# A change to a kernel

A Trainium2 kernel in raw Bass. Each change is traced through the code before it is run; then its result is given, and at the end why.

## The inputs

From the reference program:

~~~python
kernel_name = 'mk_adaln_d2_jaxref_r8_0af8b9'
~~~

The reference program's inputs, by name, type and shape:

~~~text
L0_attn_x: float32 [4, 1024, 128]
L0_attn_qkv_w: float32 [128, 384]
L0_attn_qkv_b: float32 [384]
L0_attn_out_w: float32 [128, 128]
L0_attn_out_b: float32 [128]
L0_attn_proj: float32 [16, 8, 64]
L0_ffn_Wr: float32 [128, 64]
L0_ffn_br: float32 [64]
L0_ffn_Wup: float32 [64, 128, 32]
L0_ffn_bup: float32 [64, 32]
L0_ffn_Wgate: float32 [64, 128, 32]
L0_ffn_bgate: float32 [64, 32]
L0_ffn_Wdown: float32 [64, 32, 128]
L0_ffn_bdown: float32 [64, 128]
L0_c: float32 [4, 128]
L0_wmod: float32 [128, 768]
L1_attn_W_qkv: float32 [384, 128]
L1_attn_W_out: float32 [128, 128]
L1_attn_b_out: float32 [128]
L1_ffn_w_gate: float32 [352, 128]
L1_ffn_w_up: float32 [352, 128]
L1_ffn_w_down: float32 [128, 352]
L1_c: float32 [4, 128]
L1_wmod: float32 [128, 768]
~~~

## The kernel

This version passes the check below. Parts that the changes do not touch are left out, as marked.

~~~python
from contextlib import ExitStack
import concourse.bass as bass
from concourse import mybir
F32 = mybir.dt.float32
F16 = mybir.dt.float16
BF16 = mybir.dt.bfloat16
U32 = mybir.dt.uint32
ALU = mybir.AluOpType
ACT = mybir.ActivationFunctionType
AX = mybir.AxisListType
ds = bass.ds
P = 128
NB = 4
L = 1024
T = NB * L
ST = 512
NC = L // P
WS = 64.0
NH, HD, MF = 16, 8, 64
E, HH = 64, 32
GS, NG = 64, T // 64
BUDGET = NG * 16
EBLK = E * HH // P
FS = 32768.0
LN_EPS = 1e-5
FIRST = 1
I_FF = 352
NBLK = [128, 128, 96]
QW = 6 * P + I_FF
class Chain:
    def __init__(self, eng, sem, turn=None, per=0, first=0):
        self.eng, self.sem, self.turn, self.per, self.n, self.first = eng, sem, turn, per, 0, first
    def __call__(self, ins):
        self.n += 1
        ins.then_inc(self.sem, 1)
        base = 0 if self.turn is None else self.turn * self.per
        self.eng.wait_ge(self.sem, base + self.first + self.n)
    def end(self):
        assert self.turn is None or self.n == self.per, self.n
# ... lines 40 to 47 left out
def fp4_rounding(nc, step, src, n, w):
    sc, rc, xn, m = w["sc"][:, 0:n // 16], w["rc"][:, 0:n // 16], w["xn"][:, 0:n], w["m"][:, 0:n]
    step(nc.vector.tensor_reduce(sc, blocks(src), AX.X, ALU.max, apply_absolute_value=True))
# ... lines 51 to 58 left out
def fp4_quant(nc, step, src, dst, n, w):
    xn = w["xn"][:, 0:n]
# ... lines 61 to 64 left out
def program(nc, x, qkv_w, qkv_b, out_w, out_b, proj, Wr, br, Wup, bup, Wgate, bgate, Wdown, bdown,
# ... lines 66 to 70 left out
    with ctx:
        def sb(name, shape, dt=F32):
            return ctx.enter_context(nc.sbuf_tensor(name, shape, dt))
        def scoped(stage):
            taken = []
            def stand(dma=()):
                for h in taken:
                    nc.sync.sem_inc(h, 16 if h in dma else FIRST)
                nc.all_engine_barrier()
            def clear():
                nums = sorted(h.num for h in taken)
                runs = [n for n in nums if n - 1 not in nums]
                for first in runs:
                    last = next(n for n in nums if n >= first and n + 1 not in nums)
                    nc.gpsimd.sem_clear(range(first, last + 1))
                nc.all_engine_barrier()
            def sem(name):
                taken.append(stage.enter_context(nc.semaphore(name)))
                return taken[-1]
            stage.callback(clear)
            return sem, stand
        bank = [ctx.enter_context(nc.psum_tensor(f"bank{i}", [P, ST], F32)) for i in range(8)]
        XT = sb("XT", [P, T])
        Hhi, Hlo = sb("Hhi", [P, T], F16), sb("Hlo", [P, T], F16)
        ident = sb("ident", [P, P])
        mean_w = sb("mean_w", [P, P])
        centre_w = sb("centre_w", [P, P])
        eps_ln = sb("eps_ln", [P, 1])
        mod = sb("mod", [P, 2, 6, NB])
        ga_bo = sb("ga_bo", [P, 2, NB])
        gb_tile = sb("gb_tile", [P, NB, L // ST])
        Wf = [[sb(f"Wf{i}{j}", [P, NH * MF], F16) for j in "hl"] for i in "qk"]
        Wv = [sb(f"Wv{j}", [P, P], F16) for j in "hl"]
        bf = sb("bf", [P, 8, 2])
        bv = sb("bv", [P, P])
        Wo0 = sb("Wo0", [P, P])
        causal = sb("causal", [P, P])
        Wrs = [sb(f"Wrs{j}", [P, E], F16) for j in "hl"]
        brb = sb("brb", [P, E])
        RS = sb("RS", [P, T // 2])
        keys = sb("keys", [P, T // 2])
        F2 = sb("F2", [P, T], F16)
        Wu = [sb(f"Wu{j}", [P, E * HH], F16) for j in "hl"]
        Wg = [sb(f"Wg{j}", [P, E * HH], F16) for j in "hl"]
        Wd = sb("Wd", [P, EBLK, P])
        bu, bg = sb("bu", [P, EBLK]), sb("bg", [P, EBLK])
        bd = [sb(f"bd{j}", [P, P], F16) for j in "hl"]
        spread = sb("spread", [P, EBLK, P], F16)
        ones16 = sb("ones16", [P, P], F16)
        ones32 = sb("ones32", [P, P])
        W1 = [sb(f"W1{j}", [P, 3 * P], F16) for j in "hl"]
# ... lines 122 to 129 stand in the diff
            wqkT = tb("wqkT", [P, 2 * P])
            projbd = tb("projbd", [P, NH * MF])
            bqk = tb("bqk", [P, 2])
            cT = tb("cT", [P, 2, NB])
            wm = tb("wm", [P, 2, 6 * P])
            bo = tb("bo", [P, 2])
            sgn, mag = tb("sgn", [P, 2, NB]), tb("mag", [P, 2, NB])
            wr_f, bd_f = tb("wr_f", [P, E]), tb("bd_f", [P, P])
            wu_f, wg_f = tb("wu_f", [P, E * HH]), tb("wg_f", [P, E * HH])
            w1_f, wo1_f = tb("w1_f", [P, 3, P]), tb("wo1_f", [P, P])
            wq_n, wq_q = tb("wq_n", [P, QW]), tb("wq_q", [P, QW])
            work = {k: tb("prep_" + k, [P, QW]) for k in ("xn", "m")}
            work |= {k: tb("prep_" + k, [P, QW // 16]) for k in ("sc", "rc")}
# ... lines 143 to 149 stand in the diff
            s_mod = sem("prep_mod")
# ... lines 151 to 162 stand in the diff
                    step = Chain(pool, s_const)
                    nc.gpsimd.memset(projbd[:], 0.0).then_inc(s_zero, 1)
                    nc.gpsimd.memset(wq_n[:], 0.0).then_inc(s_zero, 1)
                    pool.wait_ge(s_zero, 2)
                    step(nc.gpsimd.memset(ident[:], 1.0))
                    step(nc.gpsimd.affine_select(out=ident[:], in_=ident[:], compare_op=ALU.is_equal, fill=0.0,
                                                 base=0, pattern=[[-1, P]], channel_multiplier=1))
# ... lines 170 to 172 left out
                    step(nc.gpsimd.memset(mean_w[:], 1.0 / P))
                    step(nc.gpsimd.memset(eps_ln[:], LN_EPS))
                    step(nc.gpsimd.memset(ones16[:], 1.0))
                    step(nc.gpsimd.memset(ones32[:], 1.0))
                    step(nc.gpsimd.memset(spread[:], 1.0))
                    for part in range(2):
                        v = spread[E * part:E * part + E, :, :].rearrange("p k (a c) -> p k a c", c=HH)
# ... lines 180 to 204 stand in the diff
                    load(2, s_l1, w1_f[:], W_qkv1.rearrange("(a p) d -> p a d", p=P))
                    load(2, s_l1, wo1_f[:], W_out1[:, :])
                    for i, w in enumerate((w_gate, w_up)):
                        for k, n in enumerate(NBLK):
                            load(2, s_l1, wq_n[0:n, (3 * i + k) * P:(3 * i + k + 1) * P], w[P * k:P * k + n, :])
                    load(2, s_l1, wq_n[:, 6 * P:QW], w_down[:, :])
                    load(1, s_ew, wr_f[:], Wr[:, :])
                    load(1, s_ew, brb[:], br[:].partition_broadcast(P))
                    load(1, s_ew, wu_f[:].rearrange("p (e h) -> p e h", h=HH), Wup.rearrange("e d h -> d e h"))
                    load(1, s_ew, wg_f[:].rearrange("p (e h) -> p e h", h=HH), Wgate.rearrange("e d h -> d e h"))
                    load(1, s_ew, Wd[:], Wdown.rearrange("(k a) h d -> (a h) k d", a=4))
                    load(1, s_ew, bu[:], bup.rearrange("(k a) h -> (a h) k", a=4))
# ... lines 217 to 231 stand in the diff
                    for i in range(8):
                        pe.wait_ge(s_x[i], 16)
                        pe.wait_ge(s_xtd[i % 2], i // 2)
                        for c in range(4):
                            t = nc.tensor.transpose(bank[i % 2][:, c * P:(c + 1) * P], xin[:, i, c, :], ident[:])
                        t.then_inc(s_xt[i % 2], 1)
                    pe.wait_ge(s_silu, 1)
                    for l in range(2):
                        for j in range(6):
                            n = (l * 6 + j) * NB
# ... lines 242 to 247 stand in the diff
                    pe.wait_ge(s_wqtd, 1)
                    for i in range(2):
                        for k in range(2):
                            nc.tensor.matmul(bank[4 + 2 * i + k][:, :], wqkT[:, i * P:(i + 1) * P],
                                             projbd[:, k * ST:(k + 1) * ST], start=True, stop=True).then_inc(s_wf, 1)
                    for p in range(8):
# ... lines 254 to 261 stand in the diff
                    pe.wait_ge(s_q4, 1)
                    for k, n in enumerate(NBLK):
                        for i in range(2):
                            nc.tensor.transpose(bank[5 + i][:, k * P:k * P + n],
                                                wq_q[0:n, (3 * i + k) * P:(3 * i + k + 1) * P], ident[0:n, 0:n])
                        t = nc.tensor.transpose(bank[7][0:n, k * P:(k + 1) * P],
# ... lines 268 to 270 left out
                def _(dve):
                    step = Chain(dve, s_dve)
                    dve.wait_ge(s_const, N_CONST)
                    nc.vector.tensor_tensor(centre_w[:], ident[:], mean_w[:], ALU.subtract)
                    dve.wait_ge(s_mod, 1)
                    step(nc.vector.tensor_copy(mod[:].rearrange("p l j b -> p (l j b)"), bank[2][:, 0:12 * NB]))
                    for j in (1, 4):
                        step(nc.vector.tensor_scalar(mod[:, :, j, :], mod[:, :, j, :], 1.0, None, ALU.add))
                    for j in (2, 5):
                        step(nc.vector.tensor_scalar(sgn[:], mod[:, :, j, :], 0.0, 2.0, ALU.is_ge, ALU.mult))
                        step(nc.vector.scalar_tensor_tensor(mag[:], mod[:, :, j, :], -1.0, mod[:, :, j, :], ALU.mult, ALU.max))
                        step(nc.vector.tensor_scalar(mag[:], mag[:], 0.25, None, ALU.max))
                        step(nc.vector.scalar_tensor_tensor(mod[:, :, j, :], sgn[:], 1.0, mag[:], ALU.subtract, ALU.mult))
                    for l in range(2):
                        step(nc.vector.tensor_scalar(ga_bo[:, l, :], mod[:, l, 2, :], bo[:, l:l + 1], None, ALU.mult))
                    step(nc.vector.tensor_copy(gb_tile[:], mod[:, 1, 5, :].unsqueeze(2).to_broadcast([P, NB, L // ST])))
# ... lines 287 to 289 left out
                    for i in range(2):
                        for k in range(2):
                            hi, lo = (Wf[i][j][:, k * ST:(k + 1) * ST] for j in range(2))
                            step(nc.vector.tensor_scalar(hi, bank[4 + 2 * i + k][:, :], WS, None, ALU.mult))
                            step(nc.vector.scalar_tensor_tensor(lo, bank[4 + 2 * i + k][:, :], WS, hi, ALU.mult,
                                                                ALU.subtract))
                    nc.vector.tensor_scalar(bf[:].rearrange("p a b -> p (a b)"), bank[3][:, 0:16], WS, None,
                                            ALU.mult).then_inc(s_wfd, 1)
                    def split(hi, lo, src):
# ... lines 299 to 386 stand in the diff
        while size <= SORTED_RUN:
            m = size // 2
            SORT_LOCAL.append((size, m > 1))
            while m > 1:
                SORT_LOCAL.append((m, False))
                m //= 2
            size *= 2
        def compare_exchange(dst, src, size, flip):
            a = src.rearrange("p (n k) -> p n k", k=size)
            o = dst.rearrange("p (n k) -> p n k", k=size)
# ... lines 397 to 402 left out
        class Router:
            def __init__(self, tag, tmp, sem, ps_c, ps_v):
                def tb(name, shape):
                    return [tmp.enter_context(nc.sbuf_tensor(f"{tag}_{name}{j}", shape, F32)) for j in range(2)]
                self.sq, self.xn, self.rs = (tb(n, [P, ST]) for n in ("sq", "xn", "rs"))
                self.hf = self.sq
                self.pr = tb("pr", [P, 4, E])
                self.mx, self.sm, self.rc = (tb(n, [P, 4]) for n in ("mx", "sm", "rc"))
                self.ps_c, self.ps_v = ps_c, ps_v
                self.s = {n: sem(f"{tag}_{n}") for n in (
# ... lines 413 to 416 left out
            def centre(self, pe, a, u, j):
                nc.tensor.matmul(self.ps_c[j][:, :], centre_w[:], XT[:, ds(a * L + j * ST, ST)], start=True,
                                 stop=True).then_inc(self.s["cen"], 1)
            def variance(self, pe, u, j):
                pe.wait_ge(*self.done(u, j, "sq"))
                nc.tensor.matmul(self.ps_v[j][:, :], mean_w[:], self.sq[j][:], start=True,
                                 stop=True).then_inc(self.s["var"], 1)
            def logits(self, pe, a, u, j):
                pe.wait_ge(*self.done(u, j, "ln"))
                pe.wait_ge(*self.done(u, j, "lo"))
# ... lines 427 to 436 left out
            def square(self, act, u, j):
                act.wait_ge(*self.done(u, j, "cen"))
                nc.scalar.activation(self.sq[j][:], self.ps_c[j][:, :], ACT.Square).then_inc(self.s["sq"], 1)
            def inverse_root(self, act, u):
                for j in range(2):
                    act.wait_ge(*self.done(u, j, "var"))
                    nc.scalar.activation(self.rs[j][:], self.ps_v[j][:, :], ACT.Ln,
                                         bias=eps_ln[:]).then_inc(self.s["ln"], 1)
                for j in range(2):
                    act.wait_ge(*self.done(u, j, "ln"))
                    nc.scalar.activation(self.rs[j][:], self.rs[j][:], ACT.Exp, scale=-0.5).then_inc(self.s["rs"], 1)
            def h_high(self, act, a, u, j):
                act.wait_ge(*self.done(u, j, "xn"))
                act.nop(nofuse=True)
                nc.scalar.activation(Hhi[:, ds(a * L + j * ST, ST)], self.xn[j][:], ACT.Identity,
                                     bias=mod[:, 0, 3, ds(a, 1)],
                                     scale=mod[:, 0, 4, ds(a, 1)]).then_inc(self.s["hi"], 1)
            def exponent(self, act, u, j):
                act.wait_ge(*self.done(u, j, "lg"))
                nc.scalar.activation(self.pr[j][:], self.pr[j][:], ACT.Exp).then_inc(self.s["ex"], 1)
            def take_centred(self, dve, u, j):
                dve.wait_ge(self.s["sort"], FIRST + u * len(SORT_LOCAL))
                dve.wait_ge(*self.done(u, j, "sq"))
                nc.vector.tensor_copy(self.xn[j][:], self.ps_c[j][:, :]).then_inc(self.s["xc"], 1)
            def normalise(self, dve, a, u, j):
                dve.wait_ge(*self.done(u, j, "xc"))
                dve.wait_ge(*self.done(u, j, "rs"))
                nc.vector.tensor_tensor(self.xn[j][:], self.xn[j][:], self.rs[j][:], ALU.mult).then_inc(self.s["xn"], 1)
                dve.wait_ge(*self.done(u, j, "xn"))
                nc.vector.tensor_scalar(self.hf[j][:], self.xn[j][:], mod[:, 0, 4, ds(a, 1)], mod[:, 0, 3, ds(a, 1)],
                                        ALU.mult, ALU.add).then_inc(self.s["h"], 1)
            def h_low(self, dve, a, u, j):
                own = ds(a * L + j * ST, ST)
                dve.wait_ge(*self.done(u, j, "hi"))
                dve.wait_ge(*self.done(u, j, "h"))
                nc.vector.tensor_tensor(Hlo[:, own], self.hf[j][:], Hhi[:, own], ALU.subtract).then_inc(self.s["lo"], 1)
            def less_maximum(self, dve, u, j):
# ... lines 474 to 480 left out
                nc.vector.tensor_tensor(lg[:], lg[:], self.mx[j][:].unsqueeze(2).to_broadcast([P, 4, E]),
                                        ALU.subtract).then_inc(self.s["lg"], 1)
# ... lines 483 to 494 left out
            def sort(self, dve, a, u, first, last):
                own = ds(a * SORTED_RUN, SORTED_RUN)
                for i in range(first, last):
# ... lines 498 to 501 left out
                    src = RS[:, own] if i == 0 else self.xn[(i + 1) % 2][:]
                    dst = keys[:, own] if i == len(SORT_LOCAL) - 1 else self.xn[i % 2][:]
                    compare_exchange(dst, src, *SORT_LOCAL[i]).then_inc(self.s["sort"], 1)
        def causal_attention():
            with ExitStack() as tmp:
                sem, stand = scoped(tmp)
                def tb(name, shape):
                    return tmp.enter_context(nc.sbuf_tensor("att_" + name, shape, F32))
# ... lines 510 to 519 left out
                cT = tb("cT", [P, ST])
# ... lines 521 to 528 left out
                rt = Router("att_rt", tmp, sem, (psO, psS), psF)
# ... lines 530 to 534 left out
                with nc.Block() as block:
                    @block.gpsimd
                    def _(pool):
                        step = Chain(pool, s["preset"], first=FIRST)
                        step(nc.gpsimd.memset(qblk[64:128, :, 0, :], 0.0))
                        step(nc.gpsimd.memset(qblk[0:64, :, 1, :], 0.0))
                        step(nc.gpsimd.memset(v1[:], 0.0))
                        step(nc.gpsimd.memset(v1[:, :, :, :, HD:HD + 1], 1.0))
                    @block.tensor
                    def _(pe):
                        pe.wait_ge(s["preset"], FIRST + 4)
                        def batch(b, a):
# ... lines 547 to 560 left out
                            def out_proj(sc):
                                take_psM()
                                nc.tensor.matmul(psM[:, :], Wo0[:], cT[:], start=True, stop=True).then_inc(s["Y"], 1)
                                free[0] = (s["yd"], b * 2 + sc + 1)
                            for c in range(NC):
                                sc, cc = c // 4, c % 4
                                own = slice(cc * P, cc * P + P)
                                if cc == 0:
                                    cols = ds(b * L + sc * ST, ST)
                                    for p in range(8):
# ... lines 571 to 586 left out
                                        split_mm(nc, psQ[p % 2][:, :], Wf[0][0][:, w], Wf[0][1][:, w], Hhi[:, cols],
                                                 Hlo[:, cols]).then_inc(s["f"], 1)
                                        if p > 1:
                                            pe.wait_ge(s["ka"], FIRST + n - 1)
                                        split_mm(nc, psK[p % 2][:, :], Wf[1][0][:, w], Wf[1][1][:, w], Hhi[:, cols],
                                                 Hlo[:, cols]).then_inc(s["f"], 1)
# ... lines 593 to 682 left out
                    def _(act):
                        def batch(b, a):
# ... lines 685 to 687 left out
                            def gated(sc):
# ... lines 689 to 691 left out
                                nc.scalar.activation(yt[:], psM[:, :], ACT.Identity, bias=ga_bo[:, 0, ds(b, 1)],
                                                     scale=mod[:, 0, 2, ds(b, 1)]).then_inc(s["yd"], 1)
                            for c in range(NC):
                                sc = c // 4
                                if c % 4 == 0:
                                    for p in range(8):
                                        n = b * 32 + sc * 16 + 2 * p
                                        act.wait_ge(s["f"], FIRST + n + 1)
                                        nc.scalar.activation(qblk[0:64, p, 0, :], psQ[p % 2][0:64, :], ACT.Relu,
                                                             bias=bf[0:64, p, 0:1]).then_inc(s["qa"], 1)
# ... lines 702 to 820 left out
                def tb(name, shape, dt=F32):
                    return tmp.enter_context(nc.sbuf_tensor("so_" + name, shape, dt))
# ... lines 823 to 1111 left out
                def tb(name, n, shape=[P, ST]):
                    return [tmp.enter_context(nc.sbuf_tensor(f"ex_{name}{j}", shape, F32)) for j in range(n)]
# ... lines 1114 to 1122 left out
                    def _(sp):
                        def load(t, i):
                            sp.dma_start(pg[i % 4][:], hidden[:, ds(t, 1), 2 * i:2 * i + 2, :].rearrange(
                                "p t k c -> p (t k) c")).then_inc(s_pg[i % 4], 16)
                        def buffer_used(t, i):
                            for k in (2 * i, 2 * i + 1):
                                sp.wait_ge(s_hh[k % 4], FIRST + t * 4 + k // 4 + 1)
                        for i in range(4):
                            load(0, i)
                        with sp.Fori(0, NT - 1) as t:
                            for i in range(4):
                                buffer_used(t, i)
                                load(t, i + 4)
                            for i in range(4):
                                buffer_used(t, i + 4)
                                load(t + 1, i)
                        for i in range(4):
                            buffer_used(NT - 1, i)
                            load(NT - 1, i + 4)
# ... lines 1142 to 1193 left out
        def linear_attention():
            EPS = 1e-6
            NT, CH = T // ST, ST // P
            with ExitStack() as tmp:
                sem, stand = scoped(tmp)
                def tb(name, shape):
                    return tmp.enter_context(nc.sbuf_tensor("la_" + name, shape, F32))
# ... lines 1201 to 1216 left out
                with nc.Block() as block:
                    @block.gpsimd
                    def _(pool):
                        for i in range(4):
                            nc.gpsimd.memset(vt[i][:, P:P + 1], 1.0).then_inc(s_one, 1)
# ... lines 1222 to 1248 left out
                    def _(act):
                        with act.Fori(0, NB) as b:
                            for c in range(NC):
                                i, use = c % 4, b * 2 + c // 4
                                act.wait_ge(s_kv[i], FIRST + use + 1)
                                act.wait_ge(s_acc[i], FIRST + use)
                                nc.scalar.copy(vt[i][:, 0:P], psKV[i][:, P:2 * P]).then_inc(s_v[i], 1)
                    @block.vector
                    def _(dve):
                        with dve.Fori(0, NB) as b:
                            for c in range(NC):
                                i, use = c % 4, b * 2 + c // 4
                                dve.wait_ge(s_v[i], FIRST + use + 1)
                                dve.wait_ge(s_acc[i], FIRST + use)
                                nc.vector.tensor_scalar(kt[i][:], psKV[i][:, 0:P], 0.0, WS * EPS, ALU.max,
                                                        ALU.add).then_inc(s_k[i], 1)
                                if c in (2, 6):
                                    j = c // 4
                                    dve.wait_ge(s_q[j], FIRST + b + 1)
                                    nc.vector.tensor_scalar(qT[:, ds(b * L + j * ST, ST)], psQ[j][:, :], 0.0, WS * EPS,
                                                            ALU.max, ALU.add).then_inc(s_qd[j], 1)
                            dve.wait_ge(s_acc[3], FIRST + b * 2 + 2)
                            nc.vector.tensor_copy(kv[:, ds(b, 1), :].rearrange("p b k -> p (b k)"),
                                                  psA[:, 0:P + 1]).then_inc(s_kvd, 1)
                psN, psD, psT, psO = bank[0:2], bank[2:4], bank[4:6], bank[6:8]
                with nc.Block() as block:
                    @block.tensor
                    def _(pe):
# ... lines 1277 to 1307 left out
                    def _(act):
                        for t in range(NT + 1):
                            if t < NT:
                                upto(act, s_t, t + 1)
                                upto(act, s_o, t - 1)
                                nc.scalar.copy(atT[t % 2][:], psT[t % 2][:, :]).then_inc(s_tc, 1)
                            if t > 0:
                                n, b = t - 1, (t - 1) // 2
                                upto(act, s_o, n + 1)
                                upto(act, s_x, n - 1)
                                nc.scalar.activation(ot[n % 2][:], psO[n % 2][:, :], ACT.Identity,
                                                     bias=ga_bo[:, 1, b:b + 1],
                                                     scale=mod[:, 1, 2, b:b + 1]).then_inc(s_ot, 1)
                    @block.vector
                    def _(dve):
                        for t in range(NT + 2):
                            if t < NT:
                                j = t % 2
                                upto(dve, s_nd, t + 1)
                                nc.vector.tensor_scalar(dn[j][:], psD[j][:, 0:CH], WS * WS * EPS, WS, ALU.add,
                                                        ALU.mult).then_inc(s_dn, 1)
                                upto(dve, s_dn, t + 1)
                                nc.vector.reciprocal(rd[j][:], dn[j][:]).then_inc(s_rd, 1)
                                upto(dve, s_rd, t + 1)
                                upto(dve, s_t, t - 1)
                                nc.vector.tensor_tensor(at[j][:].rearrange("p (c e) -> p c e", e=P),
                                                        psN[j][:, :].rearrange("p (c e) -> p c e", e=P),
                                                        rd[j][:].unsqueeze(2).to_broadcast([P, CH, P]),
                                                        ALU.mult).then_inc(s_at, 1)
                            if t > 1:
                                own = slice((t - 2) * ST, (t - 1) * ST)
                                upto(dve, s_ot, t - 1)
                                nc.vector.tensor_tensor(XT[:, own], XT[:, own], ot[t % 2][:], ALU.add).then_inc(s_x, 1)
        def fp4_network():
            CH = ST // P
            NT = T // ST
            with ExitStack() as tmp:
                sem, stand = scoped(tmp)
                def tb(name, shape, dt=F32):
                    return tmp.enter_context(nc.sbuf_tensor("ff_" + name, shape, dt))
# ... lines 1348 to 1357 left out
                s_hs, s_T1, s_xq, s_T2, s_e2, s_GU, s_sg, s_m, s_T3, s_e3, s_hq, s_Y, s_xo, s_T4, s_e4, s_out, s_dve = (
# ... lines 1359 to 1372 left out
                with nc.Block() as block:
                    @block.tensor
                    def _(pe):
# ... lines 1376 to 1441 left out
                    def _(act):
                        def take_h(t):
                            upto(act, s_T1, t)
                            act.nop(nofuse=True)
                            nc.scalar.copy(hs[:], H32[:, ds(t * ST, ST)]).then_inc(s_hs, 1)
# ... lines 1447 to 1450 left out
                        def silu(t, c):
                            upto(act, s_GU, t * CH + c + 1)
                            upto(act, s_m, t * CH + c - 1)
                            nc.scalar.activation(sg[c % 2][:], psG[c % 2][:, 0:I_FF], ACT.Silu).then_inc(s_sg, 1)
# ... lines 1455 to 1490 left out
                    def _(dve):
# ... lines 1492 to 1506 left out
                        def add_x(t):
                            upto(dve, s_Y, t + 1)
                            upto(dve, s_T4, t)
                            nc.vector.scalar_tensor_tensor(xo[:], psY[:, :], gate[:, ds(t, 1)], XT[:, ds(t * ST, ST)],
                                                           ALU.mult, ALU.add).then_inc(s_xo, 1)
# ... lines 1512 to 1531 left out
                        with dve.Fori(0, NT - 3) as r:
                            step = Chain(dve, s_dve, r, ROUNDING_STEPS + FP4_STEPS, FIRST + before)
                            turn(r + 1, True, True, True)
                            step.end()
                        step = Chain(dve, s_dve, first=FIRST + before + (NT - 3) * (ROUNDING_STEPS + FP4_STEPS))
# ... lines 1537 to 1540 left out
                    def _(pool):
                        with pool.Fori(0, NT) as t:
                            xn, n = work_h["xn"], CH * I_FF
                            pool.wait_ge(s_round, FIRST + t + 1)
                            nc.gpsimd.tensor_tensor(xn[:], xn[:], work_h["m"][:], ALU.subtract).then_inc(s_grid, 1)
                            pool.wait_ge(s_grid, FIRST + t + 1)
                            pool.wait_ge(s_T3, FIRST + t * 3)
                            nc.gpsimd.tensor_tensor(blocks(hq[:]), blocks(xn[:]), by_block(work_h["sc"][:]),
                                                    ALU.mult).then_inc(s_hq, 1)
                    @block.sync
                    def _(sp):
                        with sp.Fori(0, NT) as t:
# ... lines 1553 to 1559 stand in the diff
        layer_norm("ln2", 1, 0)
        linear_attention()
        H32 = sb("H32", [P, T])
        layer_norm("ln3", 1, 3, H32)
        fp4_network()
_INS = ['L0_attn_x', 'L0_attn_qkv_w', 'L0_attn_qkv_b', 'L0_attn_out_w', 'L0_attn_out_b', 'L0_attn_proj',
# ... lines 1566 to 1568 left out
_OUTS = [((NB, L, P), 'float32')]
def kernel(**inputs):
# ... lines 1571 to 1580 left out
    for i, (shape, dtype) in enumerate(_OUTS):
# ... lines 1582 to 1586 left out
~~~

## The check

Each version is built for the chip and then run in the instruction-level simulator with its race detector on. The run must end, and the outputs must be finite and agree with the reference within bounds. A version can fail by a data race, a semaphore race, a deadlock, NaN or inf, wrong values, a read of memory that it has not written, or a refusal by the build. The simulator fills memory that was never written with NaN and refuses most reads of bytes that still belong to an earlier tile.

## Change 1, to the kernel above

~~~diff
--- before.py
+++ after.py
@@ -122,8 +122,84 @@
         Wo1 = sb("Wo1", [P, P])
         wgT, wuT = sb("wgT", [P, I_FF]), sb("wuT", [P, I_FF])
         wdT = sb("wdT", [P, 3, P])
+        def layer_norm_steps(tag, tmp, sem, l, j0, h32=None):
+            NJ = 4
+            def tb(name, dt=F32):
+                return [tmp.enter_context(nc.sbuf_tensor(f"{tag}_{name}{j}", [P, ST], dt)) for j in range(NJ)]
+            sq, rs, xn = tb("sq"), tb("rs"), tb("xn")
+            hf = tb("hf") if h32 is None else None
+            cen, var = bank[0:4], bank[4:8]
+            s_cen, s_sq, s_var, s_ln, s_rs, s_xn, s_h, s_hi, s_lo = (
+                sem(f"{tag}_{n}") for n in ("cen", "sq", "var", "ln", "rs", "xn", "h", "hi", "lo"))
+            cols = lambda t, j: ds(t * NJ * ST + j * ST, ST)
+            def on_pe(pe):
+                with pe.Fori(0, NB // 2) as t:
+                    for j in range(NJ):
+                        pe.wait_ge(s_xn, FIRST + t * NJ)
+                        nc.tensor.matmul(cen[j][:, :], centre_w[:], XT[:, cols(t, j)], start=True,
+                                         stop=True).then_inc(s_cen, 1)
+                    for j in range(NJ):
+                        pe.wait_ge(s_sq, FIRST + t * NJ + j + 1)
+                        pe.wait_ge(s_ln, FIRST + t * NJ)
+                        nc.tensor.matmul(var[j][:, :], mean_w[:], sq[j][:], start=True,
+                                         stop=True).then_inc(s_var, 1)
+            def on_act(act):
+                with act.Fori(0, NB // 2) as t:
+                    for j in range(NJ):
+                        act.wait_ge(s_cen, FIRST + t * NJ + j + 1)
+                        nc.scalar.activation(sq[j][:], cen[j][:, :], ACT.Square).then_inc(s_sq, 1)
+                    for j in range(NJ):
+                        act.wait_ge(s_var, FIRST + t * NJ + j + 1)
+                        act.wait_ge(s_xn, FIRST + t * NJ)
+                        nc.scalar.activation(rs[j][:], var[j][:, :], ACT.Ln, bias=eps_ln[:]).then_inc(s_ln, 1)
+                    for j in range(NJ):
+                        act.wait_ge(s_ln, FIRST + t * NJ + j + 1)
+                        nc.scalar.activation(rs[j][:], rs[j][:], ACT.Exp, scale=-0.5).then_inc(s_rs, 1)
+                    for j in range(NJ):
+                        b = t * 2 + j // 2
+                        act.wait_ge(s_xn, FIRST + t * NJ + j + 1)
+                        dst = Hhi if h32 is None else h32
+                        act.nop(nofuse=True)
+                        nc.scalar.activation(dst[:, cols(t, j)], xn[j][:], ACT.Identity,
+                                             bias=mod[:, l, j0, ds(b, 1)],
+                                             scale=mod[:, l, j0 + 1, ds(b, 1)]).then_inc(s_hi, 1)
+            def on_dve(dve):
+                with dve.Fori(0, NB // 2) as t:
+                    for j in range(NJ):
+                        b = t * 2 + j // 2
+                        dve.wait_ge(s_rs, FIRST + t * NJ + j + 1)
+                        dve.wait_ge(s_hi, FIRST + t * NJ)
+                        nc.vector.tensor_tensor(xn[j][:], cen[j][:, :], rs[j][:], ALU.mult).then_inc(s_xn, 1)
+                        if h32 is None:
+                            dve.wait_ge(s_xn, FIRST + t * NJ + j + 1)
+                            dve.wait_ge(s_lo, FIRST + t * NJ)
+                            nc.vector.tensor_scalar(hf[j][:], xn[j][:], mod[:, l, j0 + 1, ds(b, 1)],
+                                                    mod[:, l, j0, ds(b, 1)], ALU.mult, ALU.add).then_inc(s_h, 1)
+                    if h32 is None:
+                        for j in range(NJ):
+                            dve.wait_ge(s_hi, FIRST + t * NJ + j + 1)
+                            dve.wait_ge(s_h, FIRST + t * NJ + j + 1)
+                            nc.vector.tensor_tensor(Hlo[:, cols(t, j)], hf[j][:], Hhi[:, cols(t, j)],
+                                                    ALU.subtract).then_inc(s_lo, 1)
+            return on_pe, on_act, on_dve
+        def layer_norm(tag, l, j0, h32=None):
+            with ExitStack() as tmp:
+                sem, stand = scoped(tmp)
+                on_pe, on_act, on_dve = layer_norm_steps(tag, tmp, sem, l, j0, h32)
+                stand()
+                with nc.Block() as block:
+                    @block.tensor
+                    def _(pe):
+                        on_pe(pe)
+                    @block.scalar
+                    def _(act):
+                        on_act(act)
+                    @block.vector
+                    def _(dve):
+                        on_dve(dve)
         with ExitStack() as tmp:
             sem, _ = scoped(tmp)
+            ln_sem, ln_stand = scoped(tmp)
             def tb(name, shape, dt=F32):
                 return tmp.enter_context(nc.sbuf_tensor(name, shape, dt))
             w0 = tb("w0", [P, 3 * P])
@@ -143,7 +219,10 @@
             xin = tb("xin", [P, 8, 4, P])
             s_zero = sem("prep_zero")
             s_const = sem("prep_const")
+            s_mods = sem("prep_mods")
             s_load = sem("prep_load")
+            s_wo = sem("prep_wo")
+            s_pool = sem("prep_pool")
             s_ew = sem("prep_ew")
             s_l1 = sem("prep_l1")
             s_silu = sem("prep_silu")
@@ -151,12 +230,14 @@
             s_wqt, s_wqtd = sem("prep_wqt"), sem("prep_wqtd")
             s_wf, s_wfd = sem("prep_wf"), sem("prep_wfd")
             s_q4, s_tr, s_trd = sem("prep_q4"), sem("prep_tr"), sem("prep_trd")
-            s_dve = sem("prep_dve")
+            s_dve, s_lnd = sem("prep_dve"), sem("prep_lnd")
             s_x = [sem(f"prep_x{i}") for i in range(8)]
             s_xt = [sem(f"prep_xt{i}") for i in range(2)]
             s_xtd = [sem(f"prep_xtd{i}") for i in range(2)]
-            n_load = [0, 0, 0]
+            n_load = [0, 0, 0, 0, 0]
             N_CONST = 11
+            ln_pe, ln_act, ln_dve = layer_norm_steps("ln0", tmp, ln_sem, 0, 0)
+            ln_stand()
             with nc.allow_non_contiguous_dma("small transposed weights"), nc.Block() as block:
                 @block.gpsimd
                 def _(pool):
@@ -180,25 +261,28 @@
                         step(nc.gpsimd.affine_select(out=v, in_=v, compare_op=ALU.is_equal, fill=0.0, base=0,
                                                      pattern=[[-4, EBLK], [-1, 4], [0, HH]], channel_multiplier=1))
                     assert step.n == N_CONST
+                    pool.wait_ge(s_ew, n_load[1])
+                    step = Chain(pool, s_pool)
+                    for (hi, lo), src in ((Wrs, wr_f), (Wu, wu_f), (Wg, wg_f), (bd, bd_f)):
+                        step(nc.gpsimd.tensor_scalar(src[:], src[:], WS, None, ALU.mult))
+                        step(nc.gpsimd.tensor_copy(hi[:], src[:]))
+                        step(nc.gpsimd.tensor_tensor(lo[:], src[:], hi[:], ALU.subtract))
+                    step(nc.gpsimd.tensor_scalar(bg[:], bg[:], WS, None, ALU.mult))
                 @block.sync
                 def _(sp):
                     def load(which, s, dst, src):
                         sp.dma_start(dst, src).then_inc(s, 16)
                         n_load[which] += 16
+                    load(3, s_mods, cT[:, 0, :], c0.rearrange("b k -> k b"))
+                    load(3, s_mods, cT[:, 1, :], c1.rearrange("b k -> k b"))
+                    load(3, s_mods, wm[:, 0, :], wmod0[:, :])
+                    load(3, s_mods, wm[:, 1, :], wmod1[:, :])
+                    load(3, s_mods, bo[:, 0:1], out_b[:].unsqueeze(1))
+                    load(3, s_mods, bo[:, 1:2], b_out1[:].unsqueeze(1))
                     load(0, s_load, w0[:], qkv_w[:, :])
                     for i in range(2):
                         load(0, s_load, bqk[:, i:i + 1], qkv_b[P * i:P * (i + 1)].unsqueeze(1))
                     load(0, s_load, bv[:], qkv_b[2 * P:3 * P].partition_broadcast(P))
-                    for h in range(NH):
-                        g, r = 2 * (h // 8) + h % 2, (h // 2) % 4
-                        row = 32 * g + 8 * r
-                        load(0, s_load, Wo0[row:row + HD, :], out_w[HD * h:HD * (h + 1), :])
-                    load(0, s_load, bo[:, 0:1], out_b[:].unsqueeze(1))
-                    load(0, s_load, bo[:, 1:2], b_out1[:].unsqueeze(1))
-                    load(0, s_load, wm[:, 0, :], wmod0[:, :])
-                    load(0, s_load, wm[:, 1, :], wmod1[:, :])
-                    load(0, s_load, cT[:, 0, :], c0.rearrange("b k -> k b"))
-                    load(0, s_load, cT[:, 1, :], c1.rearrange("b k -> k b"))
                     sp.wait_ge(s_zero, 2)
                     for h in range(NH):
                         load(0, s_load, projbd[HD * h:HD * (h + 1), MF * h:MF * (h + 1)], proj[h])
@@ -217,15 +301,21 @@
                     load(1, s_ew, bg[:], bgate.rearrange("(k a) h -> (a h) k", a=4))
                     for part in range(2):
                         load(1, s_ew, bd_f[E * part:E * part + E, :], bdown[:, :])
+                    for h in range(NH):
+                        g, r = 2 * (h // 8) + h % 2, (h // 2) % 4
+                        row = 32 * g + 8 * r
+                        load(4, s_wo, Wo0[row:row + HD, :], out_w[HD * h:HD * (h + 1), :])
+                    sp.wait_ge(s_wo, n_load[4])
                 @block.scalar
                 def _(act):
                     for i in range(8):
                         act.dma_start(xin[:, i], x_t[4 * i:4 * i + 4].rearrange("s p d -> p s d")).then_inc(s_x[i], 16)
-                    act.wait_ge(s_load, n_load[0])
-                    nc.scalar.activation(cT[:], cT[:], ACT.Silu).then_inc(s_silu, 1)
                     for i in range(8):
                         act.wait_ge(s_xt[i % 2], i // 2 + 1)
                         nc.scalar.copy(XT[:, i * ST:(i + 1) * ST], bank[i % 2][:, :]).then_inc(s_xtd[i % 2], 1)
+                    act.wait_ge(s_mods, n_load[3])
+                    nc.scalar.activation(cT[:], cT[:], ACT.Silu).then_inc(s_silu, 1)
+                    ln_act(act)
                 @block.tensor
                 def _(pe):
                     pe.wait_ge(s_const, 2)
@@ -242,6 +332,7 @@
                             m = nc.tensor.matmul(bank[2][:, n:n + NB], wm[:, l, j * P:(j + 1) * P], cT[:, l, :],
                                                  start=True, stop=True)
                     m.then_inc(s_mod, 1)
+                    pe.wait_ge(s_load, n_load[0])
                     for i in range(2):
                         t = nc.tensor.transpose(bank[3][:, i * P:(i + 1) * P], w0[:, i * P:(i + 1) * P], ident[:])
                     t.then_inc(s_wqt, 1)
@@ -254,8 +345,12 @@
                         m = nc.tensor.matmul(bank[3][:, 2 * p:2 * p + 2], projbd[:, p * P:(p + 1) * P], bqk[:, :],
                                              start=True, stop=True)
                     m.then_inc(s_wf, 1)
+                    pe.wait_ge(s_wfd, 1)
+                    for i in range(2):
+                        pe.wait_ge(s_xtd[i], 4)
+                    ln_pe(pe)
+                    pe.wait_ge(s_lnd, 1)
                     pe.wait_ge(s_l1, n_load[2])
-                    pe.wait_ge(s_wfd, 1)
                     for i in range(3):
                         nc.tensor.transpose(bank[4][:, i * P:(i + 1) * P], w1_f[:, i, :], ident[:])
                     nc.tensor.transpose(bank[4][:, 3 * P:4 * P], wo1_f[:], ident[:]).then_inc(s_tr, 1)
@@ -299,88 +394,18 @@
                         step(nc.vector.tensor_scalar(hi, src, WS, None, ALU.mult))
                         step(nc.vector.scalar_tensor_tensor(lo, src, WS, hi, ALU.mult, ALU.subtract))
                     split(Wv[0][:], Wv[1][:], w0[:, 2 * P:3 * P])
+                    ln_dve(dve)
+                    nc.vector.drain().then_inc(s_lnd, 1)
                     dve.wait_ge(s_l1, n_load[2])
                     fp4_quant(nc, step, wq_n[:], wq_q[:], QW, work).then_inc(s_q4, 1)
                     dve.wait_ge(s_tr, 1)
                     split(W1[0][:], W1[1][:], bank[4][:, 0:3 * P])
                     nc.vector.tensor_copy(Wo1[:], bank[4][:, 3 * P:4 * P])
-                    dve.wait_ge(s_ew, n_load[1])
-                    split(Wrs[0][:], Wrs[1][:], wr_f[:])
-                    split(Wu[0][:], Wu[1][:], wu_f[:])
-                    split(Wg[0][:], Wg[1][:], wg_f[:])
-                    split(bd[0][:], bd[1][:], bd_f[:])
-                    step(nc.vector.tensor_scalar(bg[:], bg[:], WS, None, ALU.mult))
                     dve.wait_ge(s_tr, 2)
                     nc.vector.tensor_copy(wgT[:], bank[5][:, 0:I_FF])
                     nc.vector.tensor_copy(wuT[:], bank[6][:, 0:I_FF])
                     for k, n in enumerate(NBLK):
                         nc.vector.tensor_copy(wdT[0:n, k, :], bank[7][0:n, k * P:(k + 1) * P])
-        def layer_norm(tag, l, j0, h32=None):
-            NJ = 4
-            with ExitStack() as tmp:
-                sem, stand = scoped(tmp)
-                def tb(name, dt=F32):
-                    return [tmp.enter_context(nc.sbuf_tensor(f"{tag}_{name}{j}", [P, ST], dt)) for j in range(NJ)]
-                sq, rs, xn = tb("sq"), tb("rs"), tb("xn")
-                hf = tb("hf") if h32 is None else None
-                cen, var = bank[0:4], bank[4:8]
-                s_cen, s_sq, s_var, s_ln, s_rs, s_xn, s_h, s_hi, s_lo = (
-                    sem(f"{tag}_{n}") for n in ("cen", "sq", "var", "ln", "rs", "xn", "h", "hi", "lo"))
-                cols = lambda t, j: ds(t * NJ * ST + j * ST, ST)
-                stand()
-                with nc.Block() as block:
-                    @block.tensor
-                    def _(pe):
-                        with pe.Fori(0, NB // 2) as t:
-                            for j in range(NJ):
-                                pe.wait_ge(s_xn, FIRST + t * NJ)
-                                nc.tensor.matmul(cen[j][:, :], centre_w[:], XT[:, cols(t, j)], start=True,
-                                                 stop=True).then_inc(s_cen, 1)
-                            for j in range(NJ):
-                                pe.wait_ge(s_sq, FIRST + t * NJ + j + 1)
-                                pe.wait_ge(s_ln, FIRST + t * NJ)
-                                nc.tensor.matmul(var[j][:, :], mean_w[:], sq[j][:], start=True,
-                                                 stop=True).then_inc(s_var, 1)
-                    @block.scalar
-                    def _(act):
-                        with act.Fori(0, NB // 2) as t:
-                            for j in range(NJ):
-                                act.wait_ge(s_cen, FIRST + t * NJ + j + 1)
-                                nc.scalar.activation(sq[j][:], cen[j][:, :], ACT.Square).then_inc(s_sq, 1)
-                            for j in range(NJ):
-                                act.wait_ge(s_var, FIRST + t * NJ + j + 1)
-                                act.wait_ge(s_xn, FIRST + t * NJ)
-                                nc.scalar.activation(rs[j][:], var[j][:, :], ACT.Ln, bias=eps_ln[:]).then_inc(s_ln, 1)
-                            for j in range(NJ):
-                                act.wait_ge(s_ln, FIRST + t * NJ + j + 1)
-                                nc.scalar.activation(rs[j][:], rs[j][:], ACT.Exp, scale=-0.5).then_inc(s_rs, 1)
-                            for j in range(NJ):
-                                b = t * 2 + j // 2
-                                act.wait_ge(s_xn, FIRST + t * NJ + j + 1)
-                                dst = Hhi if h32 is None else h32
-                                act.nop(nofuse=True)
-                                nc.scalar.activation(dst[:, cols(t, j)], xn[j][:], ACT.Identity,
-                                                     bias=mod[:, l, j0, ds(b, 1)],
-                                                     scale=mod[:, l, j0 + 1, ds(b, 1)]).then_inc(s_hi, 1)
-                    @block.vector
-                    def _(dve):
-                        with dve.Fori(0, NB // 2) as t:
-                            for j in range(NJ):
-                                b = t * 2 + j // 2
-                                dve.wait_ge(s_rs, FIRST + t * NJ + j + 1)
-                                dve.wait_ge(s_hi, FIRST + t * NJ)
-                                nc.vector.tensor_tensor(xn[j][:], cen[j][:, :], rs[j][:], ALU.mult).then_inc(s_xn, 1)
-                                if h32 is None:
-                                    dve.wait_ge(s_xn, FIRST + t * NJ + j + 1)
-                                    dve.wait_ge(s_lo, FIRST + t * NJ)
-                                    nc.vector.tensor_scalar(hf[j][:], xn[j][:], mod[:, l, j0 + 1, ds(b, 1)],
-                                                            mod[:, l, j0, ds(b, 1)], ALU.mult, ALU.add).then_inc(s_h, 1)
-                            if h32 is None:
-                                for j in range(NJ):
-                                    dve.wait_ge(s_hi, FIRST + t * NJ + j + 1)
-                                    dve.wait_ge(s_h, FIRST + t * NJ + j + 1)
-                                    nc.vector.tensor_tensor(Hlo[:, cols(t, j)], hf[j][:], Hhi[:, cols(t, j)],
-                                                            ALU.subtract).then_inc(s_lo, 1)
         SORTED_RUN = L // 2
         SORT_LOCAL = []
         size = 2
@@ -1553,7 +1578,6 @@
                             sp.wait_ge(s_e4, FIRST + t + 1)
                             sp.dma_start(out_t[ds(t * CH, CH)].rearrange("c p d -> p c d"), ot[:]).then_inc(s_out, 16)
                         sp.wait_ge(s_out, 16 + NT * 16)
-        layer_norm("ln0", 0, 0)
         causal_attention()
         route()
         experts()
~~~

### Trace

1. Hunks in order.
 - Hunk 1: `layer_norm_steps` is factored out of `layer_norm`. It uses `bank[0:4]`, `bank[4:8]`, nine semaphores and tiles `sq`, `rs`, `xn`, `hf` times 4. The prep scope gains `ln_sem, ln_stand`.
 - Hunk 2: new `s_mods`, `s_wo`, `s_pool`.
 - Hunk 3: new `s_lnd`, `n_load` of five zeros, and `ln0` built with its `ln_stand()` before the prep block.
 - Hunk 4: gpsimd gains `pool.wait_ge(s_ew, n_load[1])` and 13 chained steps over `wr_f`, `wu_f`, `wg_f`, `bd_f`, `bg`. In sync, the cT/wm/bo loads move to `s_mods`.
 - Hunk 5: Wo0 loads move to `s_wo` with a sync wait. On scalar, Silu moves behind the XT copies and `ln_act` follows.
 - Hunks 6 and 7: tensor waits `s_load`, then `s_wfd` and `s_xtd`, runs `ln_pe`, and waits `s_lnd`.
 - Hunk 8: vector runs `ln_dve` and a drain with `s_lnd`. Its `s_ew` wait, four splits and bg scaling go, and the old `layer_norm` goes.
 - Hunk 9: the late `layer_norm("ln0", 0, 0)` call goes.

2. Space. Persistent tiles per partition: XT 16384, Hhi and Hlo 16384, three 128-wide constants 1536, eps/mod/ga_bo/gb_tile 260, Wf 8192, Wv 512, bf 64, bv/Wo0/causal 1536, Wrs and brb 512, RS and keys 16384, F2 8192, Wu and Wg 16384, Wd 8192, bu/bg 128, bd 512, spread 4096, ones 768, W1 1536, Wo1 512, wgT/wuT 2816, wdT 1536. The sum is 106436. Prep: w0 1536, wqkT 1024, projbd 4096, small tiles 112, wm 6144, wr_f and bd_f 768, wu_f and wg_f 16384, w1_f and wo1_f 2048, wq 8960, work 9520, xin 16384. The sum is 66976. The new ln tiles are 16 x 2048 = 32768. The total is 206180 against about 212992 usable (SBUF page of the Trainium skill). It fits with about 6.6 KiB left.

3. PSUM handover to ln0. Banks 0 and 1 are read by ACT's XT copies; `pe.wait_ge(s_xtd[i], 4)` covers four copies each (i = 0,2,4,6 and 1,3,5,7). Bank 2 is read by the `mod` copy, and banks 3 to 7 by the Wf and bf steps. All of these precede the `s_wfd` increment on DVE, and `pe.wait_ge(s_wfd, 1)` stands before `ln_pe`. Closed by those two waits.

4. ln0 counts. FIRST = 1 is added to each ln semaphore by `ln_stand()`, followed by a barrier.
 - Trip t=0: PE waits s_xn >= 1 (met) and makes cen 0..3, so s_cen = 5. ACT needs 2..5 and squares, s_sq = 5. PE needs 2..5 and s_ln >= 1, s_var = 5. ACT does Ln and Exp, s_rs = 5. DVE makes xn and h. ACT's hi needs s_xn 2..5, and lo needs s_hi 2..5.
 - Trip t=1, the last: PE needs s_xn >= 5, which is met; hi needs up to 9, and so does lo.
 There is no cycle. The outer order is PE transposes, then ACT copies, then Silu, then mod matmuls, then Wf. PE does not wait for Silu before its eight groups of four transposes, so moving Silu back creates no cycle.

5. Inputs of ln0. `mod` is finished on DVE before `s_wfd`. `centre_w` is an earlier DVE instruction with later chained ones between it and `s_wfd`. `mean_w` and `eps_ln` come from the pool, and DVE waits `s_const` for 11. ACT learns of all of them through s_cen. After ln0, PE writes bank 4 only after `s_lnd`. DVE reaches that drain after reading cen and after waiting s_rs for ACT's last var read, so the banks are free.

6. Moved loads. cT, wm and bo are six DMAs, so `n_load[3]` = 96. ACT is written after sync and waits 96, and DVE's read of `bo` follows `s_mod`, behind Silu. PE reads w0, bqk and projbd after `s_load`. Wo0 gives 16 x 16 = 256, taken by sync after its own loads. Each of these closes on a count read after its loads in the sync body were traced.

7. The gpsimd block. Question: what is `n_load[1]` when `pool.wait_ge(s_ew, n_load[1])` is built? `n_load = [0, 0, 0, 0, 0]` is set just before the block. The only line that raises it is `n_load[which] += 16` inside `load`, which lives in the `@block.sync` body, written below the `@block.gpsimd` body. The scalar, tensor and vector bodies come after sync and see filled counts. With bodies traced in textual order, the pool passes the Python integer 0, and the wait is `s_ew >= 0`, always met. An integer argument is not revised when the list changes later.

8. Consequence. The pool's first step is `tensor_scalar(src[:], src[:], WS, ...)` on `wr_f`, in place. The writer is `load(1, s_ew, wr_f[:], Wr[:, :])`, a DMA queued after the mods, w0, bqk, bv, sixteen proj and the layer 1 loads. Could another edge order it? The pool's other waits are on `s_zero`, `s_const` and `s_pool`, all fed by itself. Sync waits `s_zero` 2, which orders the pool's memsets before the DMAs, not the DMAs before the pool's reads. So the DMA write and the pool's read and write of `wr_f` have no order either way; the same holds for `wu_f`, `wg_f`, `bd_f` and `bg`. The DMA page of the Trainium skill makes the full completion count the only ordering there is. If the pool arrives first it also reads bytes never written.

9. Correction to the reach of step 8: the removed DVE line `dve.wait_ge(s_ew, n_load[1])` was the only other printed wait on `s_ew`. Wd, bu and brb are thus also unwaited before later stages, and `sem_clear` at scope end is unordered with the `s_ew` increments. That semaphore race is met later than the pool's access.

10. Operand legality of the pool steps: all SBUF, fp32 in and fp16 or fp32 out, no PSUM. `Chain(pool, s_pool)` waits after every step, so the hi and lo steps are ordered among themselves.

11. Ranking. The unordered pool access against the `s_ew` DMAs is first and holds on every schedule. An unwritten read with NaN depends on timing, and the clear race comes at the end of the scope. The one reservation is that the builder's tracing order of block bodies is not printed; the counts in the other bodies fit textual order. The forecast is a data race on `wr_f` and its fellows.

Verdict before the run: it fails with a data race (chance of passing: 17 in 100).

### Result

The version read memory that it had not written, or went out of bounds.

~~~text
RuntimeError: Attempt to read data for sbuf tensor wr_f (id: 59) accessed memory that's uninitialized
~~~

## Trying a fix

Steps 7 and 8 found it. `wr_f` in the message is the input of the pool's first `tensor_scalar`, behind `s_ew >= 0`. The pool needs 144, for nine loads of 16, as a number fixed before its body; no other count is read above `@block.sync`.

~~~diff
--- before.py
+++ after.py
@@ -237,4 +237,5 @@
             n_load = [0, 0, 0, 0, 0]
             N_CONST = 11
+            N_EW = 9 * 16
             ln_pe, ln_act, ln_dve = layer_norm_steps("ln0", tmp, ln_sem, 0, 0)
             ln_stand()
@@ -262,5 +263,5 @@
                                                      pattern=[[-4, EBLK], [-1, 4], [0, HH]], channel_multiplier=1))
                     assert step.n == N_CONST
-                    pool.wait_ge(s_ew, n_load[1])
+                    pool.wait_ge(s_ew, N_EW)
                     step = Chain(pool, s_pool)
                     for (hi, lo), src in ((Wrs, wr_f), (Wu, wu_f), (Wg, wg_f), (bd, bd_f)):
@@ -306,4 +307,5 @@
                         row = 32 * g + 8 * r
                         load(4, s_wo, Wo0[row:row + HD, :], out_w[HD * h:HD * (h + 1), :])
+                    assert n_load[1] == N_EW
                     sp.wait_ge(s_wo, n_load[4])
                 @block.scalar
~~~

The wait now covers `wr_f`, `brb`, `wu_f`, `wg_f`, `Wd`, `bu`, `bg` and both halves of `bd_f`: 9 x 16 = 144, which the assertion verifies. It also closes the `s_ew` increments before the clear. Sync waits only for the pool's early `s_zero`, so no cycle arises. No space is added. The remaining risk is a race in the merged ln0 that the first stop hid. Chance of passing: 86 in 100.

The patched version passed the check.

The pass confirms that the full count of 144 on the pool, with the change kept, cures the fault; the patched version was not run on a chip. The count of 144 also covers `brb`, `Wd` and `bu`, which the pool does not read; nine loads share `s_ew`, so no smaller count shows that `wr_f` or any other one of them has landed. `N_EW` is kept by hand under the assertion. "Sync waits only for the pool's early `s_zero`" is too narrow: sync also has `sp.wait_ge(s_wo, n_load[4])`, on its own loads, so no cycle follows.

## Why change 1 failed

A wait whose count is a Python integer, such as `n_load[1]`, takes it as it stands when its body is traced. Before the change the DVE body, below sync, held the `s_ew` wait and the splits, so its count was full. That the bodies are traced in textual order is not printed, but the two runs fit it.

A chip is exposed too: the DMA page of the Trainium skill makes the full completion count the only ordering, so the pool could scale and split stale bytes.

The trace in hindsight. The cause was right in steps 7 and 8; step 11 ranked the outcomes wrongly. It set the data race first and said "An unwritten read with NaN depends on timing". Step 8 itself had placed the `wr_f` DMA behind dozens of others on sync, while the pool has only two memsets and 11 steps before its read. No other printed line writes `wr_f` before that read, so the checker refuses the first read outright, and that read comes before the late write that would complete a race. Step 8 lists both outcomes without asking which access happens first.

Step 9 agrees with the printed code: with the pool's wait empty, no printed line waits for the `s_ew` loads. The failing run stopped before the end of the scope, so it does not show the clear race. The patched version has the full `s_ew` wait on the pool, the engine that later issues `sem_clear`. Step 6 stands: its waits are in the scalar and tensor bodies, below sync, and in sync itself after its own loads. Step 10 has a slip that does not touch the outcome: its "fp32 in" is not true of `tensor_tensor(lo[:], src[:], hi[:], ALU.subtract)`, whose second input `hi` is fp16.

To carry over. When a wait moves to another engine's block body and takes its count from a Python variable, check that the body filling the variable is traced earlier. If the wait is then empty and the buffer has no earlier writer, ask whether the read comes before the late DMA write: that makes an uninitialised read, not a race report.
